# A change to a kernel

A Trainium2 kernel in raw Bass for eight cores. Each change is traced through the code before it is run; then its result is given, and at the end why.

## The inputs

From the reference program:

~~~python
kernel_name = 'mk_seq_postln_d1_jaxref_1024_f1c22a'
~~~

The reference program's inputs, by name, type and shape, before any split over the cores:

~~~text
L0_attn_src: float32 [2, 8192, 1024]
L0_attn_ln1_g: float32 [1024]
L0_attn_ln1_b: float32 [1024]
L0_attn_ln2_g: float32 [1024]
L0_attn_ln2_b: float32 [1024]
L0_attn_W1: float32 [1024, 4096]
L0_attn_b1: float32 [4096]
L0_attn_W2: float32 [4096, 1024]
L0_attn_b2: float32 [1024]
L0_ffn_Wg: float32 [8, 1024]
L0_ffn_bg: float32 [8]
L0_ffn_w1: float32 [8, 2048, 1024]
L0_ffn_w2: float32 [8, 1024, 1024]
~~~

## The kernel

This version passes the check below. Parts that the changes do not touch are left out, as marked.

~~~python
import numpy as np
import ml_dtypes
import concourse.bass as bass
import concourse.mybir as mybir
from concourse.bass_utils import run_bass_kernel_spmd
F32 = mybir.dt.float32
BF16 = mybir.dt.bfloat16
I32 = mybir.dt.int32
U32 = mybir.dt.uint32
AF = mybir.ActivationFunctionType
ALU = mybir.AluOpType
AX = mybir.AxisListType
NCORES = 8
T = 2048
HALO = 256
TH = T + 2 * HALO
D = 1024
DC = 8
H = 16
S = 8192
DFF = 4096
NHC = DFF // 128
NT = T // 128
NKT = TH // 128
NB = NT // 2
NU = NT * 8
E = 8
MDFF = 2048
LN_EPS = 1e-5
CAP = 640
CT = CAP // 128
CH = CAP // 2
NSLOT = E * CAP
ROW = 1088
BIG = 4096.0
W_CT = 512
W_F = 520
W_S = 528
W_T = 536
PRE = (0, 1, 2, 4, 6)
SBUF_BASE = 16512
SBUF_END = 229376 - 64
class Bump:
    def __init__(self, lo, hi):
        self.at, self.hi = lo, hi
    def take(self, nbytes):
        o = (self.at + 31) // 32 * 32
        self.at = o + nbytes
        assert self.at <= self.hi, (self.at, self.hi)
        return o
class Builder:
    def __init__(self):
        nc = self.nc = bass.Bass("TRN2", target_bir_lowering=False)
        assert nc.sbuf_base <= SBUF_BASE, nc.sbuf_base
        self.te, self.ve, self.se, self.sy, self.ge = nc.tensor, nc.vector, nc.scalar, nc.sync, nc.gpsimd
        self.n_own = 0
        self.r_slot = nc.gpsimd.to_reg(NSLOT - 1)
        self.r_tok = nc.gpsimd.to_reg(T - 1)
        self.dram()
        self.sbuf()
        self.sems()
        self.sp_attention()
        self.pool_attention()
# ... lines 64 to 72 left out
    def dram(self):
        nc = self.nc
        def ext(name, shape, dt=F32):
            return nc.dram_tensor(name, shape, dt, kind="ExternalInput").ap()
# ... lines 77 to 79 left out
        self.d_w2 = ext("w2", [DFF, D])
        self.d_b1T = ext("b1T", [128, NHC])
        self.d_rows = ext("rows", [5, D])
        self.d_bg = ext("bg", [1, E])
# ... lines 84 to 91 left out
        self.d_out = nc.dram_tensor("out", [T, D], F32, kind="ExternalOutput").ap()
        self.d_y = nc.dram_tensor("y_d", [T, D], F32, kind="Internal").ap()
        self.d_acc = nc.dram_tensor("acc_d", [T, D], F32, kind="Internal").ap()
        self.d_pw1 = nc.dram_tensor("pw1_d", [len(PRE), 128, DC, MDFF], BF16, kind="Internal").ap()
        self.d_pw2 = nc.dram_tensor("pw2_d", [len(PRE), 128, DC, D], BF16, kind="Internal").ap()
        self.d_xg = nc.dram_tensor("xg_d", [NSLOT, ROW // 2], I32, kind="Internal").ap()
    def sbuf(self):
        nc = self.nc
        def at(name, shape, dt, off):
            return nc.alloc_sbuf_tensor_at(name, shape, dt, offset=off).ap()
        cb = Bump(SBUF_BASE, SBUF_BASE + 4352)
        def con(name, shape, dt):
            n = int(np.prod(shape[1:])) * (2 if dt == BF16 else 4)
            return at(name, shape, dt, cb.take(n))
# ... lines 106 to 111 left out
        self.BG = con("bg_s", [128, E], F32)
        self.B1T = con("b1t_s", [128, NHC], F32)
        self.MISC = con("misc_s", [128, 48], F32)
        self.VONES = con("vones_s", [128, NKT], BF16)
# ... lines 116 to 125 left out
        self.ST = [con(f"st{k}_s", [128, 12], F32) for k in range(4)]
        self.MV = [con(f"mv{k}_s", [128, 2], F32) for k in range(4)]
        self.VE = [con(f"vee{k}_s", [128, 1], F32) for k in range(4)]
        self.RS = [con(f"rs{k}_s", [128, 1], F32) for k in range(4)]
        self.RD = [con(f"rd{k}_s", [128, 6], F32) for k in range(2)]
        g = self.G = {}
# ... lines 132 to 150 left out
        RO = W2O + 65536
        self.W1 = at("w1_s", [128, DC, DFF], BF16, W1O)
        self.W2 = at("w2_s", [128, NHC, D], BF16, W2O)
        nb = Bump(RO, SBUF_END)
        u01 = nb.take(2 * 4096)
# ... lines 156 to 160 left out
        RA = nb.at
# ... lines 162 to 165 left out
        x = Bump(W2O + 49152, W2O + 65536)
        self.ES = at("es", [128, 4, 1280], BF16, x.take(4 * 2560))
        self.TMP = at("tmpa", [128, 2, 384], F32, x.take(2 * 1536))
        self.ONESF = at("onesf_s", [1, 128], F32, x.take(512))
        self.IDENTF = at("identf_s", [128, 128], F32, x.take(512))
        b = Bump(RA, SBUF_END)
        u23 = b.take(2 * 4096)
        self.U = [at("u0", [128, D], F32, u01), at("u1", [128, D], F32, u01 + 4096),
                  at("u2", [128, D], F32, u23), at("u3", [128, D], F32, u23 + 4096)]
        self.HQ = at("hq", [128, NHC, 256], BF16, b.take(16384))
        self.UT = at("ut", [128, DC, 256], BF16, b.take(4096))
        self.G2 = at("g2_s", [128, D], F32, b.take(4096))
        self.B2F = at("b2f_s", [3, D], F32, u23 + 4096)
        self.B2R = at("b2r_s", [3, D], BF16, b.take(2048))
        self.B2L = at("b2l_s", [128, D], F32, b.take(4096))
        self.SB = [at(f"sb{k}", [128, D], F32, b.take(4096)) for k in range(2)]
        self.HII = [at(f"hi{k}", [128, ROW // 2], I32, b.take(ROW * 2)) for k in range(2)]
        self.HI = [x.bitcast(BF16) for x in self.HII]
        self.LO = at("lo", [128, D], BF16, b.take(2048))
        self.HT = at("ht", [128, DC, 128], BF16, b.take(2048))
        self.W1E = [at(f"w1e{k}", [128, DC, MDFF], BF16, W1O + 32768 * k) for k in range(2)]
        self.W2E = [at(f"w2e{k}", [128, DC, D], BF16, W2O + 16384 * k) for k in range(2)]
        w = Bump(W2O + 32768, W2O + 65536)
        self.XT = [at(f"xt{k}", [128, DC, CAP], BF16, w.take(DC * CAP * 2)) for k in range(2)]
        self.AB = at("ab", [128, DC, CAP], BF16, w.take(DC * CAP * 2))
        c = Bump(RO, SBUF_END)
        self.XGI = [at(f"xgs{k}", [128, CT, ROW // 2], I32, c.take(CT * ROW * 2)) for k in range(2)]
        self.GA = [at(f"ga{k}", [128, D], F32, c.take(4096)) for k in range(8)]
        self.OS = [at(f"os{k}", [128, D], F32, c.take(4096)) for k in range(3)]
        self.SG = [at(f"sg{k}", [128, CAP], BF16, c.take(CAP * 2)) for k in range(2)]
        self.XGS = [x.bitcast(BF16) for x in self.XGI]
        self.XGF = [x.bitcast(F32) for x in self.XGI]
        f = Bump(RO, SBUF_END)
        self.FX = at("fx", [128, 4, D], BF16, f.take(8192))
        self.FY = at("fy", [128, 4, D], F32, f.take(16384))
        self.FXT = at("fxt", [128, DC, 512], BF16, f.take(8192))
        self.FA = at("fa", [128, DC, 512], BF16, f.take(8192))
        self.FSG = at("fsg", [128, 512], BF16, f.take(1024))
        self.FO = at("fo", [128, D], F32, f.take(4096))
        self.PS = nc.alloc_psum_tensor("ps", [128, 8, 512], F32).ap()
        self.PSB = self.PS.bitcast(BF16)
    def sems(self):
        sem = self.nc.alloc_semaphore
        self.c_key = [sem(f"c_key{k}") for k in range(7)]
        self.c_row = [sem(f"c_row{k}") for k in range(6)]
        self.c_ident, self.c_const, self.c_ffc, self.c_b2, self.c_g2 = (
            sem("c_" + x) for x in ("ident", "const", "ffc", "b2", "g2"))
        self.c_w1, self.c_w2, self.c_init = sem("c_w1"), sem("c_w2"), sem("c_init")
        self.c_y = [sem(f"c_y{k}") for k in range(3)]
        self.c_u = [sem(f"c_u{k}") for k in range(4)]
        self.c_acc = [sem(f"c_acc{k}") for k in range(4)]
        self.c_res = [sem(f"c_res{k}") for k in range(2)]
        self.c_sc = [sem(f"c_sc{k}") for k in range(2)]
        self.c_pw = [sem(f"c_pw{k}") for k in range(len(PRE))]
        self.c_e1 = [sem(f"c_e1{k}") for k in range(2)]
        self.c_e2 = [sem(f"c_e2{k}") for k in range(2)]
        self.c_d1 = [sem(f"c_d1{k}") for k in range(2)]
        self.c_d2 = [sem(f"c_d2{k}") for k in range(2)]
        self.c_xg = [sem(f"c_xg{k}") for k in range(2)]
        self.c_ga = [sem(f"c_ga{k}") for k in range(8)]
        self.c_gs = [sem(f"c_gs{k}") for k in range(8)]
        self.c_os = [sem(f"c_os{k}") for k in range(3)]
        self.v_own = sem("v_own")
        self.t_max, self.v_max = sem("t_max"), sem("v_max")
        self.t_s4, self.t_s, self.s_p, self.v_mask, self.t_pv = (
            sem(x) for x in ("t_s4", "t_s", "s_p", "v_mask", "t_pv"))
        self.v_div, self.v_y, self.p_val = sem("v_div"), sem("v_y"), sem("p_val")
        self.v_var = [sem(f"v_var{k}") for k in range(3)]
        self.p_rs = [sem(f"p_rs{k}") for k in range(3)]
        self.v_u, self.s_ub, self.t_ut, self.s_ut = (sem(x) for x in ("v_u", "s_ub", "t_ut", "s_ut"))
        self.v_hii, self.v_b2, self.p_res = sem("v_hii"), sem("v_b2"), sem("p_res")
        self.t_h, self.s_h, self.t_ff, self.t_q = (sem(x) for x in ("t_h", "s_h", "t_ff", "t_q"))
        self.v_ff, self.v_res, self.v_x = sem("v_ff"), sem("v_res"), sem("v_x")
        self.s_hi, self.v_lo, self.t_hi, self.s_hiT, self.t_gh, self.t_lo, self.s_loT, self.t_g = (
            sem(x) for x in ("s_hi", "v_lo", "t_hi", "s_hiT", "t_gh", "t_lo", "s_loT", "t_g"))
        self.v_df, self.s_ex, self.v_ind, self.t_cnt, self.v_cum, self.v_slot = (
            sem(x) for x in ("v_df", "s_ex", "v_ind", "t_cnt", "v_cum", "v_slot"))
        self.v_flag, self.p_zero = sem("v_flag"), sem("p_zero")
        self.t_xt, self.s_xt, self.v_xt = sem("t_xt"), sem("s_xt"), sem("v_xt")
        self.t_gate, self.t_up, self.s_silu, self.v_ab, self.t_o = (
            sem(x) for x in ("t_gate", "t_up", "s_silu", "v_ab", "t_o"))
        self.v_acc, self.v_mvar, self.p_mrs, self.v_out = (sem(x) for x in ("v_acc", "v_mvar", "p_mrs", "v_out"))
    def own(self, ins):
        self.n_own += 1
        ins.then_inc(self.v_own, 1)
        self.ve.wait_ge(self.v_own, self.n_own)
    def preload_set(self, name):
        from concourse.hw_specs import get_activation_tables
        names = list(get_activation_tables(self.nc.m.arch).keys())
        self.se.add_instruction(mybir.InstLoadActFuncSet(
            name=self.nc.get_next_instruction_name(), act_func_set_id=names.index(name),
            ins=[], outs=[]))
    def stats(self, k, src, var_ready):
        ve = self.ve
        ve.bn_stats(self.ST[k][:, 0:6], src[:, 0:512])
        self.own(ve.bn_stats(self.ST[k][:, 6:12], src[:, 512:1024]))
        self.own(ve.bn_aggr(self.MV[k], self.ST[k]))
        ve.tensor_scalar_add(self.VE[k], self.MV[k][:, 1:2], LN_EPS).then_inc(var_ready, 1)
    def rstd(self, k, ready):
        self.ge.tensor_tensor(self.RS[k], self.VE[k], self.MH, ALU.pow).then_inc(ready, 1)
    def sp_attention(self):
        sy = self.sy
        sy.dma_start(out=self.IDENT, in_=self.d_ident).then_inc(self.c_ident, 16)
        sy.dma_start(out=self.VONES, in_=self.d_vones).then_inc(self.c_const, 16)
        sy.dma_start(out=self.TRI, in_=self.d_tri).then_inc(self.c_const, 16)
# ... lines 271 to 291 left out
    def load_row(self, kt):
        self.sy.dma_start(out=self.SF[:, kt % 6],
                          in_=self.d_srcP[128 * kt:128 * kt + 128, :]).then_inc(self.c_row[kt % 6], 16)
    def load_u(self, t):
        sy = self.sy
        sy.wait_ge(self.c_y[t % 3], 16 * (t // 3 + 1))
        sy.dma_start(out=self.U[t % 4], in_=self.d_y[128 * t:128 * t + 128, :]).then_inc(self.c_u[t % 4], 16)
    def pool_attention(self):
        ge = self.ge
# ... lines 301 to 309 left out
        for i in range(NT):
            if i + 5 < NKT:
                if i >= 2:
                    ge.wait_ge(self.t_pv, 8 * (i - 1))
                self.build_v(i + 5)
            if i >= 1 and i + 6 < NKT:
                ge.wait_ge(self.t_s, 8 * i)
                self.load_key(i + 6)
# ... lines 318 to 325 left out
    def load_key(self, kt):
        self.ge.dma_start(out=self.SRCB[:, kt % 7], in_=self.d_srcTB[kt]).then_inc(self.c_key[kt % 7], 16)
    def build_v(self, kt):
        ge, sl = self.ge, kt % 7
        ge.wait_ge(self.c_row[kt % 6], 16 * (kt // 6 + 1))
        ge.tensor_copy(self.VTOK[:, sl, :, 64:65], self.VONES[:, kt:kt + 1].unsqueeze(1).broadcast_to([128, H, 1]))
        ge.tensor_copy(self.VTOK[:, sl, :, 0:64],
                       self.SF[:, kt % 6].rearrange("p (h d) -> p h d", h=H)).then_inc(self.p_val, 1)
    def load_w(self, i):
        if i < 8:
            r = self.d_w1.rearrange("(c p) n -> p c n", p=128)
            self.ge.dma_start(out=self.W1[:, i, :], in_=r[:, i, :]).then_inc(self.c_w1, 16)
        else:
            j = 4 * (i - 8)
            r = self.d_w2.rearrange("(c p) n -> p c n", p=128)
            self.ge.dma_start(out=self.W2[:, j:j + 4, :], in_=r[:, j:j + 4, :]).then_inc(self.c_w2, 16)
    def act_attention(self):
        se = self.se
        self.preload_set("exp_and_others")
        se.wait_ge(self.v_max, 4)
        for n in range(NU):
            b0 = 3 * (n % 2)
            se.wait_ge(self.t_s, n + 1)
            if n >= 4:
                se.wait_ge(self.t_pv, n - 3)
            src = bass.AP(self.PS.tensor, self.PS.offset + 512 * b0, [[4096, 128], [896, 2], [1, 640]])
            se.activation(self.ES[:, n % 4, :].rearrange("p (h k) -> p h k", h=2), src, AF.Exp,
                          bias=self.NEGM).then_inc(self.s_p, 1)
    def pe_attention(self):
        te, PS = self.te, self.PS
# ... lines 356 to 371 left out
        te, PS = self.te, self.PS
# ... lines 373 to 390 left out
    def pe_values(self, n):
        te, PS = self.te, self.PS
        i, hp = divmod(n, 8)
        g = 3 * i + hp // 3
        if hp == 0:
            te.wait_ge(self.p_val, i + 5)
        if hp % 3 == 0 and g >= 2:
            te.wait_ge(self.v_div, g - 1)
        te.wait_ge(self.v_mask, n + 1)
# ... lines 400 to 406 left out
    def dve_attention(self):
        ve, PS = self.ve, self.PS
# ... lines 409 to 422 left out
        for n in range(NU + 4):
            if 1 <= n < NU + 1:
                self.dve_mask(n - 1)
            if n >= 4 and n % 8 in (6, 1, 3):
                self.dve_divide(n - 4)
            if n == NU - 12:
# ... lines 429 to 436 left out
    def dve_mask(self, n):
        tri = self.TRI.unsqueeze(1).broadcast_to([128, 2, 2, 128])
        e = bass.AP(self.ES.tensor, self.ES.offset + (n % 4) * 1280, [[5120, 128], [640, 2], [512, 2], [1, 128]])
        self.ve.wait_ge(self.s_p, n + 1)
        self.ve.tensor_mul(e, e, tri).then_inc(self.v_mask, 1)
    def dve_divide(self, n):
        ve = self.ve
# ... lines 444 to 457 left out
    def affine(self, t):
        ve, k, u = self.ve, t % 2, self.U[t % 4]
        self.own(ve.scalar_tensor_tensor(u, u, self.MV[k][:, 0:1], self.G1, ALU.subtract, ALU.mult))
        ve.wait_ge(self.p_rs[0], t + 1)
        ve.scalar_tensor_tensor(u, u, self.RS[k], self.B1, ALU.mult, ALU.add).then_inc(self.v_u, 1)
    def sp_ffn(self):
        sy = self.sy
        self.attention_done(sy)
        self.rows_stored(sy)
        sy.dma_start(out=self.B2F, in_=self.d_rows[4:5, :].broadcast_to([3, D])).then_inc(self.c_b2, 16)
# ... lines 468 to 485 left out
    def attention_done(self, eng):
        eng.wait_ge(self.t_pv, NU)
        eng.wait_ge(self.s_p, NU)
        eng.wait_ge(self.v_y, 3 * NT)
        eng.wait_ge(self.v_u, 2)
    def rows_stored(self, eng):
        for t in range(NT - 3, NT):
            eng.wait_ge(self.c_y[t % 3], 16 * (t // 3 + 1))
    def load_res(self, t):
        self.sy.dma_start(out=self.SB[t % 2], in_=self.d_srcP[HALO + 128 * t:HALO + 128 * t + 128, :]
                          ).then_inc(self.c_res[t % 2], 16)
    def sp_post(self, t):
        sy = self.sy
        sy.wait_ge(self.v_x, t + 1)
        sy.dma_start(out=self.d_acc[128 * t:128 * t + 128, :], in_=self.U[t % 4]).then_inc(self.c_acc[t % 4], 16)
        if t + 2 < NT:
            sy.wait_ge(self.v_res, t + 1)
            self.load_res(t + 2)
    def pool_ffn(self):
        ge = self.ge
# ... lines 506 to 532 left out
    def pool_res(self, t):
        ge = self.ge
        ge.wait_ge(self.c_res[t % 2], 16 * (t // 2 + 1))
        ge.tensor_add(self.SB[t % 2], self.SB[t % 2], self.B2L).then_inc(self.p_res, 1)
    def pool_prep(self, t):
        self.ge.wait_ge(self.v_var[0], t + 1)
        self.rstd(t % 2, self.p_rs[0])
    def pool_post(self, t):
        ge = self.ge
        ge.wait_ge(self.v_var[1], t + 1)
        self.rstd(2 + t % 2, self.p_rs[1])
        ge.wait_ge(self.v_var[2], t + 1)
        self.rstd(2 + t % 2, self.p_rs[2])
        if t + 2 < NT:
            self.pool_res(t + 2)
    def precast(self, n):
        x, part = divmod(n, 3)
        if part < 2:
            lo = 4 * part
            out = self.d_pw1[x][:, lo:lo + 4, :]
            in_ = self.d_mw1[PRE[x]].rearrange("(c p) n -> p c n", p=128)[:, lo:lo + 4, :]
        else:
            out, in_ = self.d_pw2[x], self.d_mw2[PRE[x]].rearrange("(c p) n -> p c n", p=128)
        self.ge.dma_start(out=out, in_=in_).then_inc(self.c_pw[x], 16)
    def scatter(self, t):
        ge = self.ge
        ge.wait_ge(self.v_slot, t + 1)
        ge.wait_ge(self.s_hi, t + 1)
        ge.wait_ge(self.c_init, 16)
        for a in range(2):
            ge.indirect_dma_start(
                out=self.d_xg, out_offset=bass.IndirectOffsetOnAxis(ap=self.SI[t % 2][:, a:a + 1], axis=0),
                in_=self.HII[t % 2], in_offset=None, bounds_check=self.r_slot, oob_is_err=False
            ).then_inc(self.c_sc[t % 2], 16)
    def act_ffn(self):
        se = self.se
        self.attention_done(se)
        for t in (0, 1):
            self.act_cast(t)
            self.act_ut(t)
        se.wait_ge(self.v_hii, 3)
        se.wait_ge(self.c_ffc, 112)
        se.dma_start(out=self.d_xg.rearrange("(t p) c -> p t c", p=128),
                     in_=self.HII[1].unsqueeze(1).broadcast_to([128, NSLOT // 128, ROW // 2])
                     ).then_inc(self.c_init, 16)
        for b in range(NB):
            pa, pb, ta = 2 * b - 2, 2 * b - 1, 2 * b
            for hc in range(NHC):
                n = b * NHC + hc
                se.wait_ge(self.t_h, n + 1)
                se.activation(self.HQ[:, hc, :], self.PS[:, n % 2, 0:256], AF.Relu,
                              bias=self.B1T[:, hc:hc + 1]).then_inc(self.s_h, 1)
                if b == 0:
                    continue
                if hc == 1:
                    self.act_hiT(pa)
                if hc == 4:
                    self.act_loT(pa)
                if hc == 7:
                    self.act_gate(pa)
                if hc == 12:
                    self.act_hi(pb)
                if hc == 14:
                    self.act_hiT(pb)
                if hc == 17:
                    self.act_loT(pb)
                if hc == 20:
                    self.act_gate(pb)
            if b + 1 < NB:
                self.act_cast(ta + 2)
                se.wait_ge(self.t_h, NHC * (b + 1))
                self.act_ut(ta + 2)
                self.act_cast(ta + 3)
                self.act_ut(ta + 3)
            self.act_hi(ta)
        self.act_hiT(NT - 2)
        self.act_loT(NT - 2)
        self.act_gate(NT - 2)
        self.act_hi(NT - 1)
# ... lines 612 to 614 left out
    def act_cast(self, t):
        se = self.se
        se.wait_ge(self.v_u, t + 1)
        if t > 0:
            se.wait_ge(self.t_ut, t)
        se.copy(self.UBF, self.U[t % 4]).then_inc(self.s_ub, 1)
    def act_ut(self, t):
        se, c = self.se, 128 * (t % 2)
        se.wait_ge(self.t_ut, t + 1)
        se.copy(self.UT[:, :, c:c + 128],
                self.PSB[:, 3, :].rearrange("p (c n) -> p c n", c=DC)).then_inc(self.s_ut, 1)
    def act_hi(self, t):
        se = self.se
        se.wait_ge(self.v_x, t + 1)
        if t >= 2:
            se.wait_ge(self.c_sc[t % 2], 32 * ((t - 2) // 2 + 1))
        if t % 2:
            se.wait_ge(self.c_init, 16)
        se.copy(self.HI[t % 2][:, 0:D], self.U[t % 4]).then_inc(self.s_hi, 1)
    def act_hiT(self, t):
        se = self.se
        se.wait_ge(self.t_hi, t + 1)
        if t > 0:
            se.wait_ge(self.t_g, t)
        se.copy(self.HT, self.PSB[:, 3, :].rearrange("p (c n) -> p c n", c=DC)).then_inc(self.s_hiT, 1)
    def act_loT(self, t):
        se = self.se
        se.wait_ge(self.t_lo, t + 1)
        se.wait_ge(self.t_gh, t + 1)
        se.copy(self.HT, self.PSB[:, 3, :].rearrange("p (c n) -> p c n", c=DC)).then_inc(self.s_loT, 1)
    def act_gate(self, t):
        self.se.wait_ge(self.v_df, t + 1)
        self.se.activation(self.G["ex"], self.G["df"], AF.Exp).then_inc(self.s_ex, 1)
    def pe_ffn(self):
        te, PS = self.te, self.PS
        self.attention_done(te)
        for t in (0, 1):
            te.wait_ge(self.s_ub, t + 1)
            if t == 1:
                te.wait_ge(self.s_ut, 1)
            self.pe_turn(self.UBF, self.t_ut)
        te.wait_ge(self.c_w1, 128)
        for b in range(NB):
            pa, pb, ta, tb = 2 * b - 2, 2 * b - 1, 2 * b, 2 * b + 1
            te.wait_ge(self.s_ut, tb + 1)
            for hc in range(NHC):
                n = b * NHC + hc
                if n >= 2:
                    te.wait_ge(self.s_h, n - 1)
                for dc in range(DC):
                    mm = te.matmul(PS[:, n % 2, 0:256], self.W1[:, dc, 128 * hc:128 * hc + 128], self.UT[:, dc, :],
                                   start=(dc == 0), stop=(dc == DC - 1))
                mm.then_inc(self.t_h, 1)
                if b == 0:
                    continue
                if hc == 1:
                    self.pe_hi(pa)
                if hc == 4:
                    self.pe_lo(pa)
                if hc == 7:
                    self.pe_gate(pa)
                if hc == 12:
                    self.pe_count(pa)
                if hc == 14:
                    self.pe_hi(pb)
                if hc == 17:
                    self.pe_lo(pb)
                if hc == 20:
                    self.pe_gate(pb)
                if hc == 24:
                    self.pe_count(pb)
            te.wait_ge(self.c_w2, 128)
            te.wait_ge(self.v_b2, 1)
            for k, t in enumerate((ta, tb)):
                if t >= 2:
                    te.wait_ge(self.v_ff, t - 1)
                for hf in range(2):
                    te.matmul(PS[:, 4 + 2 * k + hf, :], self.ONESB[0:3, :], self.B2R[:, 512 * hf:512 * hf + 512],
                              start=True, stop=False)
                for hc in range(NHC):
                    te.wait_ge(self.s_h, b * NHC + hc + 1)
                    for hf in range(2):
                        mm = te.matmul(PS[:, 4 + 2 * k + hf, :], self.HQ[:, hc, 128 * k:128 * k + 128],
                                       self.W2[:, hc, 512 * hf:512 * hf + 512], start=False, stop=(hc == NHC - 1))
                    if t == NT - 1 and hc in (7, 15):
                        mm.then_inc(self.t_q, 1)
                    if k == 0 and b + 1 < NB and hc in (8, 22):
                        x = ta + 2 if hc == 8 else ta + 3
                        te.wait_ge(self.s_ub, x + 1)
                        if hc == 8 and b > 0:
                            te.wait_ge(self.s_loT, pb + 1)
                        else:
                            te.wait_ge(self.s_ut, x)
                        self.pe_turn(self.UBF, self.t_ut)
                    if t == NT - 1 and hc == 25:
                        self.pe_hi(ta)
                    if t == NT - 1 and hc == 28:
                        self.pe_lo(ta)
                mm.then_inc(self.t_ff, 1)
        self.pe_gate(NT - 2)
        self.pe_count(NT - 2)
        self.pe_hi(NT - 1)
        self.pe_lo(NT - 1)
        self.pe_gate(NT - 1)
        self.pe_count(NT - 1)
    def pe_turn(self, src, done):
        for dc in range(DC):
            mm = self.te.matmul(self.PSB[:, 3, 128 * dc:128 * dc + 128], src[:, 128 * dc:128 * dc + 128], self.IDENT,
                                is_transpose=True, start=True, stop=True)
        mm.then_inc(done, 1)
    def pe_hi(self, t):
        te = self.te
        te.wait_ge(self.s_hi, t + 1)
        if t > 0:
            te.wait_ge(self.s_loT, t)
        if t + 2 < NT:
            te.wait_ge(self.s_ut, min(t // 2 * 2 + 4, NT))
        self.pe_turn(self.HI[t % 2], self.t_hi)
    def pe_lo(self, t):
        te = self.te
        te.wait_ge(self.s_hiT, t + 1)
        if t > 0:
            te.wait_ge(self.v_cum, t)
        for dc in range(DC):
            mm = te.matmul(self.PS[:, 2, 0:16], self.HT[:, dc, :], self.WGC[:, dc, :], start=(dc == 0), stop=False)
        mm.then_inc(self.t_gh, 1)
        te.wait_ge(self.v_lo, t + 1)
        self.pe_turn(self.LO, self.t_lo)
    def pe_gate(self, t):
        te = self.te
        te.wait_ge(self.s_loT, t + 1)
        for dc in range(DC):
            mm = te.matmul(self.PS[:, 2, 0:8], self.HT[:, dc, :], self.WGC[:, dc, 0:8], start=False,
                           stop=(dc == DC - 1))
        mm.then_inc(self.t_g, 1)
    def pe_count(self, t):
        te = self.te
        te.wait_ge(self.v_ind, t + 1)
        te.matmul(self.PS[:, 2, 16:24], self.SUT, self.G["ind"], start=True, stop=True)
        te.matmul(self.PS[:, 2, 24:32], self.ONESB, self.G["ind"], start=False, stop=True,
                  skip_group_check=True).then_inc(self.t_cnt, 1)
    def dve_ffn(self):
        ve = self.ve
# ... lines 758 to 768 left out
        for k in range(3):
            self.own(ve.tensor_copy(lo, self.B2F))
            m = self.MISC[0:3, 16 + k:17 + k]
            if k == 0:
                ve.tensor_scalar(self.B2R, lo, m, None, ALU.mult)
            else:
                ve.scalar_tensor_tensor(self.B2R, lo, m, self.B2R, ALU.mult, ALU.add)
# ... lines 776 to 780 left out
        for b in range(NB):
            pa, pb, ta = 2 * b - 2, 2 * b - 1, 2 * b
            if b > 0:
                self.dve_post(pb)
                self.dve_gate(pa)
                self.dve_count(pa)
                self.dve_lo(pb)
                self.dve_gate(pb)
            if b + 1 < NB:
                self.dve_prep(ta + 2)
            if b > 0:
                self.dve_count(pb)
            if b + 1 < NB:
                self.dve_prep(ta + 3)
# ... lines 795 to 802 left out
    def dve_prep(self, t):
        self.ve.wait_ge(self.c_u[t % 4], 16 * (t // 4 + 1))
        self.stats(t % 2, self.U[t % 4], self.v_var[0])
        self.affine(t)
    def dve_post(self, t):
        ve = self.ve
# ... lines 809 to 811 left out
        ve.wait_ge(self.s_ub, t + 1)
        ve.tensor_add(u, u, self.PS[:, b:b + 2, :].rearrange("p b n -> p (b n)")).then_inc(self.v_ff, 1)
        ve.wait_ge(self.v_ff, t + 1)
        self.stats(k, u, self.v_var[1])
        self.own(ve.scalar_tensor_tensor(u, u, self.MV[k][:, 0:1], self.G2, ALU.subtract, ALU.mult))
        ve.wait_ge(self.p_rs[1], t + 1)
        ve.wait_ge(self.p_res, t + 1)
        ve.scalar_tensor_tensor(u, u, self.RS[k], self.SB[t % 2], ALU.mult, ALU.add).then_inc(self.v_res, 1)
        ve.wait_ge(self.v_res, t + 1)
        self.stats(k, u, self.v_var[2])
        ve.wait_ge(self.p_rs[2], t + 1)
        ve.tensor_scalar(u, u, self.MV[k][:, 0:1], self.RS[k], ALU.subtract, ALU.mult).then_inc(self.v_x, 1)
    def dve_lo(self, t):
        ve = self.ve
        ve.wait_ge(self.s_hi, t + 1)
        if t > 0:
            ve.wait_ge(self.t_lo, t)
        ve.tensor_sub(self.LO, self.U[t % 4], self.HI[t % 2][:, 0:D]).then_inc(self.v_lo, 1)
    def dve_gate(self, t):
        ve, g, PS = self.ve, self.G, self.PS
# ... lines 832 to 841 left out
        ve.tensor_tensor(g["mm"][:, 0:1], g["ixf"][:, 0:1], g["ixf"][:, 1:2], ALU.min)
        self.own(ve.tensor_tensor(g["mm"][:, 1:2], g["ixf"][:, 0:1], g["ixf"][:, 1:2], ALU.max))
# ... lines 844 to 852 left out
        ve.tensor_scalar(hii[:, W_F:W_F + 16].rearrange("p (a e) -> p a e", a=2), g["ohm"],
                         self.MISC[:, 32 + t:33 + t], BIG, ALU.mult, ALU.add)
        ve.tensor_scalar(hii[:, W_T:W_T + 1], self.MISC[:, 32 + t:33 + t], BIG, None, ALU.add)
        ve.wait_ge(self.s_ex, t + 1)
        self.own(ve.tensor_scalar_add(g["df"], g["ex"], 1.0))
# ... lines 858 to 862 left out
    def dve_count(self, t):
        ve, g, PS = self.ve, self.G, self.PS
        ve.wait_ge(self.t_cnt, t + 1)
        self.own(ve.tensor_add(g["sl"], PS[:, 2, 16:24], self.BASEC))
        ve.tensor_add(self.BASEC, PS[:, 2, 24:32], self.BASEC).then_inc(self.v_cum, 1)
        self.own(ve.tensor_mul(g["so"], g["oh"], g["sl"].unsqueeze(1).broadcast_to([128, 2, E])))
        self.own(ve.tensor_reduce(g["sf"], g["so"], AX.X, ALU.add))
        ve.tensor_copy(self.SI[t % 2], g["sf"]).then_inc(self.v_slot, 1)
    def moe(self):
        nc, ve, g = self.nc, self.ve, self.G
        self.preload_set("silu_and_others")
        sy = self.sy
        sy.wait_ge(self.t_h, NB * NHC)
        for e in (0, 1):
            self.sp_w1e(e)
# ... lines 878 to 883 left out
        self.own(ve.tensor_reduce(g["df"], g["sl"], AX.X, ALU.max))
        ve.tensor_scalar(self.FLAG, g["df"], float(CAP), None, ALU.is_gt).then_inc(self.v_flag, 1)
        for eng in (self.te, ve, self.se, sy, self.ge):
            eng.wait_ge(self.v_flag, 1)
# ... lines 888 to 904 left out
    def ffn_done(self, eng):
        eng.wait_ge(self.t_ff, NT)
        eng.wait_ge(self.v_cum, NT)
        eng.wait_ge(self.s_loT, NT)
        for k in range(2):
            eng.wait_ge(self.c_sc[k], 16 * NT)
        for k in range(4):
            eng.wait_ge(self.c_acc[k], 4 * NT)
    def sp_w1e(self, e):
        x = PRE.index(e)
        self.sy.wait_ge(self.c_pw[x], 48)
        self.sy.dma_start(out=self.W1E[e % 2], in_=self.d_pw1[x]).then_inc(self.c_e1[e % 2], 16)
    def sp_w2e(self, e):
        self.sy.dma_start(out=self.W2E[e % 2], in_=self.d_pw2[PRE.index(e)]).then_inc(self.c_e2[e % 2], 16)
    def sp_experts(self):
        sy = self.sy
        self.ffn_done(sy)
        self.load_xg(0)
        self.load_xg(1)
        for e in range(2, E):
            if e in PRE:
                sy.wait_ge(self.t_up, DC * (e - 1))
                self.sp_w1e(e)
                sy.wait_ge(self.t_o, CT * (e - 1))
                self.sp_w2e(e)
            sy.wait_ge(self.t_xt, CT * (e - 1))
            sy.wait_ge(self.v_acc, CT * (e - 1))
            for gi in range(CT * (e - 2), CT * (e - 1)):
                sy.wait_ge(self.c_gs[gi % 8], 16 * (gi // 8 + 1))
                sy.wait_ge(self.c_os[gi % 3], 16 * (gi // 3 + 1))
            self.load_xg(e)
    def load_xg(self, e):
        self.sy.dma_start(
            out=self.XGI[e % 2], in_=self.d_xg[CAP * e:CAP * e + CAP, :].rearrange("(t p) c -> p t c", p=128)
        ).then_inc(self.c_xg[e % 2], 16)
    def pool_experts(self):
        ge = self.ge
        self.ffn_done(ge)
        for k in range(8):
            ge.memset(self.GA[k], 0.0).then_inc(self.p_zero, 1)
        ge.wait_ge(self.p_zero, 8)
        for e in range(E):
            k = e % 2
            ge.wait_ge(self.c_xg[k], 16 * (e // 2 + 1))
            for t in range(CT):
                gi = CT * e + t
                if e >= 1:
                    p = CT * (e - 1) + t
                    if t == 0:
                        for x in range(p, p + CT):
                            ge.wait_ge(self.c_gs[x % 8], 16 * (x // 8 + 1))
                if gi >= 8:
                    ge.wait_ge(self.v_out, gi - 7)
                ge.indirect_dma_start(
                    out=self.GA[gi % 8], out_offset=None, in_=self.d_acc,
                    in_offset=bass.IndirectOffsetOnAxis(ap=self.XGI[k][:, t, W_T:W_T + 1], axis=0),
                    bounds_check=self.r_tok, oob_is_err=False).then_inc(self.c_ga[gi % 8], 16)
            if 1 <= e < E - 1 and e + 1 not in PRE:
                ge.wait_ge(self.t_o, CT * e)
                ge.dma_start(out=self.W2E[1 - k], in_=self.d_mw2[e + 1].rearrange("(c p) n -> p c n", p=128)
                             ).then_inc(self.c_d2[1 - k], 16)
            load = e + 2 < E and e + 2 not in PRE
            for t in range(CT):
                gi = CT * e + t
                ge.wait_ge(self.v_mvar, gi + 1)
                self.rstd(gi % 4, self.p_mrs)
                ge.wait_ge(self.v_acc, gi + 1)
                ge.indirect_dma_start(
                    out=self.d_acc,
                    out_offset=bass.IndirectOffsetOnAxis(ap=self.XGI[k][:, t, W_F + e:W_F + e + 1], axis=0),
                    in_=self.GA[gi % 8], in_offset=None, bounds_check=self.r_tok, oob_is_err=False
                ).then_inc(self.c_gs[gi % 8], 16)
                if load and t < 4:
                    if t == 0:
                        ge.wait_ge(self.t_up, DC * (e + 1))
                    ge.dma_start(
                        out=self.W1E[k][:, 2 * t:2 * t + 2, :],
                        in_=self.d_mw1[e + 2].rearrange("(c p) n -> p c n", p=128)[:, 2 * t:2 * t + 2, :]
                    ).then_inc(self.c_d1[k], 16)
                if t > 0:
                    self.pool_out(gi - 1)
            self.pool_out(CT * e + CT - 1)
        for k in range(3):
            ge.wait_ge(self.c_os[k], 16 * len(range(k, E * CT, 3)))
        for k in range(8):
            ge.wait_ge(self.c_gs[k], 16 * len(range(k, E * CT, 8)))
    def pool_out(self, gi):
        ge, (e, t) = self.ge, divmod(gi, CT)
        ge.wait_ge(self.v_out, gi + 1)
        ge.indirect_dma_start(
            out=self.d_out,
            out_offset=bass.IndirectOffsetOnAxis(ap=self.XGI[e % 2][:, t, W_S + e:W_S + e + 1], axis=0),
            in_=self.OS[gi % 3], in_offset=None, bounds_check=self.r_tok, oob_is_err=False
        ).then_inc(self.c_os[gi % 3], 16)
    def pe_experts(self):
        te, PS = self.te, self.PS
        self.ffn_done(te)
        na = nb = 0
        for t in range(CT):
            if t == 2:
                te.wait_ge(self.s_xt, 1)
            if t == 3:
                te.wait_ge(self.v_xt, 1)
            if t == 4:
                te.wait_ge(self.s_xt, 2)
            self.pe_xt(0, t, nb)
            nb += 1
        for e in range(E):
            k = e % 2
            self.wait_w1(e)
            te.wait_ge(self.s_xt, 3 + CT * e)
            te.wait_ge(self.v_xt, 2)
            for j in range(DC):
                n = DC * e + j
                ba, bb = 2 * (na % 2), 4 + 2 * (nb % 2)
                na, nb = na + 1, nb + 1
                if j >= 2:
                    te.wait_ge(self.s_silu, n - 1)
                elif e >= 1:
                    te.wait_ge(self.v_acc, CT * e - 1 + j)
                for dc in range(DC):
                    for x in range(2):
                        mm = te.matmul(PS[:, ba + x, 0:CH], self.W1E[k][:, dc, 128 * j:128 * j + 128],
                                       self.XT[k][:, dc, CH * x:CH * x + CH], start=(dc == 0), stop=(dc == DC - 1))
                mm.then_inc(self.t_gate, 1)
                if j >= 2:
                    te.wait_ge(self.v_ab, n - 1)
                for dc in range(DC):
                    for x in range(2):
                        mm = te.matmul(PS[:, bb + x, 0:CH], self.W1E[k][:, dc, 1024 + 128 * j:1024 + 128 * j + 128],
                                       self.XT[k][:, dc, CH * x:CH * x + CH], start=(dc == 0), stop=(dc == DC - 1))
                mm.then_inc(self.t_up, 1)
            self.wait_w2(e)
            for t in range(CT):
                gi = CT * e + t
                ba = 2 * (na % 2)
                na += 1
                if t < 2:
                    te.wait_ge(self.s_silu, DC * e + 7 + t)
                else:
                    te.wait_ge(self.v_acc, gi - 1)
                for f in range(DC):
                    te.wait_ge(self.v_ab, DC * e + f + 1)
                    for hf in range(2):
                        mm = te.matmul(PS[:, ba + hf, :], self.AB[:, f, 128 * t:128 * t + 128],
                                       self.W2E[k][:, f, 512 * hf:512 * hf + 512], start=(f == 0), stop=(f == DC - 1))
                mm.then_inc(self.t_o, 1)
                if e + 1 < E:
                    if t < 2:
                        te.wait_ge(self.v_ab, DC * e + 7 + t)
                    else:
                        te.wait_ge(self.s_xt, 3 + CT * e + t - 1)
                    self.pe_xt(e + 1, t, nb)
                    nb += 1
    def wait_w1(self, e):
        if e in PRE:
            self.te.wait_ge(self.c_e1[e % 2], 16 * len([x for x in PRE if x <= e and x % 2 == e % 2]))
        else:
            self.te.wait_ge(self.c_d1[e % 2], 64 * len([x for x in range(e + 1) if x not in PRE and x % 2 == e % 2]))
    def wait_w2(self, e):
        if e in PRE:
            self.te.wait_ge(self.c_e2[e % 2], 16 * len([x for x in PRE if x <= e and x % 2 == e % 2]))
        else:
            self.te.wait_ge(self.c_d2[e % 2], 16 * len([x for x in range(e + 1) if x not in PRE and x % 2 == e % 2]))
    def pe_xt(self, e, t, nb):
        te, bank = self.te, 4 + 2 * (nb % 2)
        te.wait_ge(self.c_xg[e % 2], 16 * (e // 2 + 1))
        if t == 0 and e >= 2:
            te.wait_ge(self.t_up, DC * (e - 1))
        for dc in range(DC):
            mm = te.matmul(self.PSB[:, bank, 128 * dc:128 * dc + 128], self.XGS[e % 2][:, t, 128 * dc:128 * dc + 128],
                           self.IDENT, is_transpose=True, start=True, stop=True)
        mm.then_inc(self.t_xt, 1)
    def act_experts(self):
        se = self.se
# ... lines 1080 to 1097 left out
                for t in range(CT):
                    self.act_xt(e + 1, t, nb)
                    nb += 1
    def act_xt(self, e, t, nb):
        self.se.wait_ge(self.t_xt, CT * e + t + 1)
        self.se.copy(self.XT[e % 2][:, :, 128 * t:128 * t + 128],
                     self.PSB[:, 4 + 2 * (nb % 2), :].rearrange("p (c n) -> p c n", c=DC)).then_inc(self.s_xt, 1)
    def dve_experts(self):
        ve, PS = self.ve, self.PS
        self.ffn_done(ve)
        for t in (1, 3):
            ve.wait_ge(self.t_xt, t + 1)
            ve.tensor_copy(self.XT[0][:, :, 128 * t:128 * t + 128],
                           self.PSB[:, 6, :].rearrange("p (c n) -> p c n", c=DC)).then_inc(self.v_xt, 1)
        na, nb = 0, CT
        for e in range(E):
            k = e % 2
            for j in range(DC):
                n = DC * e + j
                bb = 4 + 2 * (nb % 2)
                na, nb = na + 1, nb + 1
                ve.wait_ge(self.s_silu, n + 1)
                ve.wait_ge(self.t_up, n + 1)
                if j == 0 and e >= 1:
                    ve.wait_ge(self.t_o, CT * e)
                ve.tensor_mul(self.AB[:, j, :].rearrange("p (x n) -> p x n", x=2),
                              self.SG[n % 2].rearrange("p (x n) -> p x n", x=2),
                              PS[:, bb:bb + 2, 0:CH]).then_inc(self.v_ab, 1)
            for t in range(CT):
                gi = CT * e + t
                ba, ga, q = 2 * (na % 2), self.GA[gi % 8], gi % 4
                na, nb = na + 1, nb + (e + 1 < E)
                ve.wait_ge(self.t_o, gi + 1)
                ve.wait_ge(self.c_ga[gi % 8], 16 * (gi // 8 + 1))
                ve.scalar_tensor_tensor(
                    ga, PS[:, ba:ba + 2, :].rearrange("p b n -> p (b n)"), self.XGF[k][:, t, W_CT + e:W_CT + e + 1], ga,
                    ALU.mult, ALU.add).then_inc(self.v_acc, 1)
                ve.wait_ge(self.v_acc, gi + 1)
                self.stats(q, ga, self.v_mvar)
                if t > 0:
                    self.dve_out(gi - 1)
            self.dve_out(CT * e + CT - 1)
    def dve_out(self, gi):
        ve, q = self.ve, gi % 4
        ve.wait_ge(self.p_mrs, gi + 1)
        if gi >= 3:
            ve.wait_ge(self.c_os[gi % 3], 16 * (gi // 3))
        ve.tensor_scalar(self.OS[gi % 3], self.GA[gi % 8], self.MV[q][:, 0:1], self.RS[q],
                         ALU.subtract, ALU.mult).then_inc(self.v_out, 1)
    def sem_dense(self):
        sem = self.nc.alloc_semaphore
        self.f_ld, self.f_st = sem("f_ld"), sem("f_st")
        self.f_tx, self.f_sx, self.f_th, self.f_ss, self.f_va, self.f_to, self.f_vy = (
            sem(x) for x in ("f_tx", "f_sx", "f_th", "f_ss", "f_va", "f_to", "f_vy"))
        self.f_var, self.f_rs, self.f_vo = sem("f_var"), sem("f_rs"), sem("f_vo")
    def pool_dense(self):
        ge = self.ge
        self.ffn_done(ge)
        ge.wait_ge(self.t_h, NB * NHC)
        for k in range(2):
            ge.wait_ge(self.c_e1[k], 16)
            ge.wait_ge(self.c_e2[k], 16)
        n = 0
        for c in range(4):
            rows = self.d_acc[512 * c:512 * c + 512, :].rearrange("(t p) n -> p t n", p=128)
            if c > 0:
                ge.wait_ge(self.f_to, 32 * c)
                ge.wait_ge(self.f_vo, 4 * c)
                ge.wait_ge(self.f_st, 64 * c)
            ge.dma_start(out=self.FX, in_=rows).then_inc(self.f_ld, 16)
            n += 1
            ge.wait_ge(self.f_ld, 16 * n)
            ge.dma_start(out=self.FY, in_=rows).then_inc(self.f_ld, 16)
            n += 1
            ge.wait_ge(self.f_ld, 16 * n)
            for e in range(E):
# ... lines 1174 to 1187 left out
    def pe_dense(self):
        te, PS = self.te, self.PS
        self.ffn_done(te)
        for c in range(4):
            te.wait_ge(self.f_ld, 16 * (18 * c + 2))
            for t in range(4):
                if c or t:
                    te.wait_ge(self.f_sx, 4 * c + t)
                for dc in range(DC):
                    mm = te.matmul(self.PSB[:, 0, 128 * dc:128 * dc + 128], self.FX[:, t, 128 * dc:128 * dc + 128],
                                   self.IDENT, is_transpose=True, start=True, stop=True)
                mm.then_inc(self.f_tx, 1)
            te.wait_ge(self.f_sx, 4 * c + 4)
            for e in range(E):
# ... lines 1202 to 1205 left out
                for j in range(DC):
                    if j:
                        te.wait_ge(self.f_va, DC * ce + j)
                    for x in range(2):
                        for dc in range(DC):
                            mm = te.matmul(PS[:, x, :], self.W1E[0][:, dc, 1024 * x + 128 * j:1024 * x + 128 * j + 128],
                                           self.FXT[:, dc, :], start=(dc == 0), stop=(dc == DC - 1))
                    mm.then_inc(self.f_th, 1)
                te.wait_ge(self.f_va, DC * ce + DC)
# ... lines 1215 to 1224 left out
        se = self.se
# ... lines 1226 to 1238 left out
    def dve_dense(self):
        ve, PS = self.ve, self.PS
        self.ffn_done(ve)
        for c in range(4):
# ... lines 1243 to 1256 left out
            for t in range(4):
# ... lines 1258 to 1260 left out
                if c or t:
                    ve.wait_ge(self.f_st, 16 * (4 * c + t))
                ve.tensor_scalar(self.FO, y, self.MV[0][:, 0:1], self.RS[0], ALU.subtract,
                                 ALU.mult).then_inc(self.f_vo, 1)
    def sp_dense(self):
        sy = self.sy
        self.ffn_done(sy)
        for n in range(16):
            sy.wait_ge(self.f_vo, n + 1)
            sy.dma_start(out=self.d_out[128 * n:128 * n + 128, :], in_=self.FO).then_inc(self.f_st, 16)
        sy.wait_ge(self.f_st, 256)
_NC_CACHE = {}
def get_nc():
    if "nc" not in _NC_CACHE:
        _NC_CACHE["nc"] = Builder().nc
    return _NC_CACHE["nc"]
def make_inputs(core, X):
# ... lines 1278 to 1285 left out
    vones = inside.reshape(NKT, 128).T.astype(np.float32).astype(bf)
    k = np.arange(128)[:, None]
    q = np.arange(128)[None, :]
    tri = np.stack([(k >= q), (k <= q)], axis=1).astype(np.float32).astype(bf)
    misc = np.zeros((128, 48), np.float32)
    misc[:, 0:16] = np.tile(np.arange(8), 2)[None, :]
    misc[0:3, 16:19] = np.eye(3)
    misc[:, 24:32] = (np.arange(8) * CAP)[None, :]
    misc[:, 32:48] = np.arange(16)[None, :] * 128 + np.arange(128)[:, None] - BIG
    f = lambda n: np.asarray(X[n], np.float32)
    return {
# ... lines 1297 to 1299 left out
        "w2": np.ascontiguousarray(f("L0_attn_W2")),
        "b1T": np.ascontiguousarray(f("L0_attn_b1").reshape(NHC, 128).T),
        "rows": np.stack([f("L0_attn_ln1_g"), f("L0_attn_ln1_b"), f("L0_attn_ln2_g"), f("L0_attn_ln2_b"),
                          f("L0_attn_b2")]),
# ... lines 1304 to 1313 left out
def kernel(**inputs):
    nc = get_nc()
    in_maps = [make_inputs(c, inputs) for c in range(NCORES)]
    res = run_bass_kernel_spmd(nc, in_maps, core_ids=list(range(NCORES)))
    out = np.empty((2, S, D), np.float32)
    for c in range(NCORES):
        b, t0 = c // 4, 2048 * (c % 4)
        out[b, t0:t0 + T] = np.asarray(res.results[c]["out"])
    return out
~~~

## The check

Each version is built for the chip and then run in the instruction-level simulator with its race detector on. The run must end, and the outputs must be finite and agree with the reference within bounds. A version can fail by a data race, a semaphore race, a deadlock, NaN or inf, wrong values, a read of memory that it has not written, or a refusal by the build. The simulator fills memory that was never written with NaN and refuses most reads of bytes that still belong to an earlier tile.

## Change 1, to the kernel above

~~~diff
--- before.py
+++ after.py
@@ -32,6 +32,8 @@
 CH = CAP // 2
 NSLOT = E * CAP
 ROW = 1088
+NOS = 4
+HBANK = (4, 5, 0, 1)
 BIG = 4096.0
 W_CT = 512
 W_F = 520
@@ -191,7 +193,7 @@
         c = Bump(RO, SBUF_END)
         self.XGI = [at(f"xgs{k}", [128, CT, ROW // 2], I32, c.take(CT * ROW * 2)) for k in range(2)]
         self.GA = [at(f"ga{k}", [128, D], F32, c.take(4096)) for k in range(8)]
-        self.OS = [at(f"os{k}", [128, D], F32, c.take(4096)) for k in range(3)]
+        self.OS = [at(f"os{k}", [128, D], F32, c.take(4096)) for k in range(NOS)]
         self.SG = [at(f"sg{k}", [128, CAP], BF16, c.take(CAP * 2)) for k in range(2)]
         self.XGS = [x.bitcast(BF16) for x in self.XGI]
         self.XGF = [x.bitcast(F32) for x in self.XGI]
@@ -224,7 +226,7 @@
         self.c_xg = [sem(f"c_xg{k}") for k in range(2)]
         self.c_ga = [sem(f"c_ga{k}") for k in range(8)]
         self.c_gs = [sem(f"c_gs{k}") for k in range(8)]
-        self.c_os = [sem(f"c_os{k}") for k in range(3)]
+        self.c_os = [sem(f"c_os{k}") for k in range(NOS)]
         self.v_own = sem("v_own")
         self.t_max, self.v_max = sem("t_max"), sem("v_max")
         self.t_s4, self.t_s, self.s_p, self.v_mask, self.t_pv = (
@@ -580,7 +582,7 @@
             for hc in range(NHC):
                 n = b * NHC + hc
                 se.wait_ge(self.t_h, n + 1)
-                se.activation(self.HQ[:, hc, :], self.PS[:, n % 2, 0:256], AF.Relu,
+                se.activation(self.HQ[:, hc, :], self.PS[:, HBANK[n % 4], 0:256], AF.Relu,
                               bias=self.B1T[:, hc:hc + 1]).then_inc(self.s_h, 1)
                 if b == 0:
                     continue
@@ -659,10 +661,12 @@
             te.wait_ge(self.s_ut, tb + 1)
             for hc in range(NHC):
                 n = b * NHC + hc
-                if n >= 2:
-                    te.wait_ge(self.s_h, n - 1)
+                if n >= 4:
+                    te.wait_ge(self.s_h, n - 3)
+                if hc == 0 and b > 0:
+                    te.wait_ge(self.v_ff, pb)
                 for dc in range(DC):
-                    mm = te.matmul(PS[:, n % 2, 0:256], self.W1[:, dc, 128 * hc:128 * hc + 128], self.UT[:, dc, :],
+                    mm = te.matmul(PS[:, HBANK[n % 4], 0:256], self.W1[:, dc, 128 * hc:128 * hc + 128], self.UT[:, dc, :],
                                    start=(dc == 0), stop=(dc == DC - 1))
                 mm.then_inc(self.t_h, 1)
                 if b == 0:
@@ -688,6 +692,8 @@
             for k, t in enumerate((ta, tb)):
                 if t >= 2:
                     te.wait_ge(self.v_ff, t - 1)
+                if k == 0:
+                    te.wait_ge(self.s_h, b * NHC + NHC - 2)
                 for hf in range(2):
                     te.matmul(PS[:, 4 + 2 * k + hf, :], self.ONESB[0:3, :], self.B2R[:, 512 * hf:512 * hf + 512],
                               start=True, stop=False)
@@ -931,7 +937,7 @@
             sy.wait_ge(self.v_acc, CT * (e - 1))
             for gi in range(CT * (e - 2), CT * (e - 1)):
                 sy.wait_ge(self.c_gs[gi % 8], 16 * (gi // 8 + 1))
-                sy.wait_ge(self.c_os[gi % 3], 16 * (gi // 3 + 1))
+                sy.wait_ge(self.c_os[gi % NOS], 16 * (gi // NOS + 1))
             self.load_xg(e)
     def load_xg(self, e):
         self.sy.dma_start(
@@ -959,6 +965,8 @@
                     out=self.GA[gi % 8], out_offset=None, in_=self.d_acc,
                     in_offset=bass.IndirectOffsetOnAxis(ap=self.XGI[k][:, t, W_T:W_T + 1], axis=0),
                     bounds_check=self.r_tok, oob_is_err=False).then_inc(self.c_ga[gi % 8], 16)
+            if e >= 1:
+                self.pool_out(CT * e - 1)
             if 1 <= e < E - 1 and e + 1 not in PRE:
                 ge.wait_ge(self.t_o, CT * e)
                 ge.dma_start(out=self.W2E[1 - k], in_=self.d_mw2[e + 1].rearrange("(c p) n -> p c n", p=128)
@@ -983,9 +991,9 @@
                     ).then_inc(self.c_d1[k], 16)
                 if t > 0:
                     self.pool_out(gi - 1)
-            self.pool_out(CT * e + CT - 1)
-        for k in range(3):
-            ge.wait_ge(self.c_os[k], 16 * len(range(k, E * CT, 3)))
+        self.pool_out(CT * E - 1)
+        for k in range(NOS):
+            ge.wait_ge(self.c_os[k], 16 * len(range(k, E * CT, NOS)))
         for k in range(8):
             ge.wait_ge(self.c_gs[k], 16 * len(range(k, E * CT, 8)))
     def pool_out(self, gi):
@@ -994,8 +1002,8 @@
         ge.indirect_dma_start(
             out=self.d_out,
             out_offset=bass.IndirectOffsetOnAxis(ap=self.XGI[e % 2][:, t, W_S + e:W_S + e + 1], axis=0),
-            in_=self.OS[gi % 3], in_offset=None, bounds_check=self.r_tok, oob_is_err=False
-        ).then_inc(self.c_os[gi % 3], 16)
+            in_=self.OS[gi % NOS], in_offset=None, bounds_check=self.r_tok, oob_is_err=False
+        ).then_inc(self.c_os[gi % NOS], 16)
     def pe_experts(self):
         te, PS = self.te, self.PS
         self.ffn_done(te)
@@ -1123,6 +1131,8 @@
                 ve.tensor_mul(self.AB[:, j, :].rearrange("p (x n) -> p x n", x=2),
                               self.SG[n % 2].rearrange("p (x n) -> p x n", x=2),
                               PS[:, bb:bb + 2, 0:CH]).then_inc(self.v_ab, 1)
+                if j == 0 and e >= 1:
+                    self.dve_out(CT * e - 1)
             for t in range(CT):
                 gi = CT * e + t
                 ba, ga, q = 2 * (na % 2), self.GA[gi % 8], gi % 4
@@ -1136,13 +1146,13 @@
                 self.stats(q, ga, self.v_mvar)
                 if t > 0:
                     self.dve_out(gi - 1)
-            self.dve_out(CT * e + CT - 1)
+        self.dve_out(CT * E - 1)
     def dve_out(self, gi):
         ve, q = self.ve, gi % 4
         ve.wait_ge(self.p_mrs, gi + 1)
-        if gi >= 3:
-            ve.wait_ge(self.c_os[gi % 3], 16 * (gi // 3))
-        ve.tensor_scalar(self.OS[gi % 3], self.GA[gi % 8], self.MV[q][:, 0:1], self.RS[q],
+        if gi >= NOS:
+            ve.wait_ge(self.c_os[gi % NOS], 16 * (gi // NOS))
+        ve.tensor_scalar(self.OS[gi % NOS], self.GA[gi % 8], self.MV[q][:, 0:1], self.RS[q],
                          ALU.subtract, ALU.mult).then_inc(self.v_out, 1)
     def sem_dense(self):
         sem = self.nc.alloc_semaphore
~~~

### Trace

1. Hunks in diff order.
 - Constants `NOS = 4`, `HBANK = (4, 5, 0, 1)`.
 - `OS` and `c_os` grow from 3 to 4; `SG` moves up 4096 bytes.
 - `act_ffn` reads hidden bank `HBANK[n % 4]`.
 - `pe_ffn` writes that bank; waits become `s_h >= n - 3` and, at `hc == 0`, `v_ff >= pb`.
 - The second FFN layer, `k == 0`, gains `s_h >= b*NHC + 30`.
 - `sp_experts`, `pool_out`, `dve_out` and the closing waits use `NOS`.
 - `pool_out(CT*e-1)` moves behind the gathers of expert e; the last tile goes after the loop.
 - `dve_out(CT*e-1)` moves behind the j = 0 `tensor_mul` of expert e; the last goes after the loop.

2. Space. From RO: XGI 2 x 5 x 2176 = 21760, GA 32768, OS 16384, SG 2560, total 73472. RO's value is left out. The FFN layout over the same range prints u01 8192 plus 55552 from `b` (u23 8192, HQ 16384, UT 4096, G2 4096, B2R 2048, B2L 4096, SB 8192, HII 4352, LO 2048, HT 2048), which is 63744 before the left-out takes. G1, B1 and UBF have no printed place and would add 10240, giving 73984. If W1 starts right after the constants, RO is 20864 + 131072 = 151936 and 77376 bytes remain. Nothing printed shows an overflow; the exact margin depends on unseen lines.

3. Do moved SG and new OS[3] meet live FFN data? On that layout they could lie over HII, LO and HT. HII's last readers are the scatters, covered by `eng.wait_ge(self.c_sc[k], 16 * NT)`. LO's last reader is `pe_turn(self.LO, ...)`, which precedes `t_lo` and hence `s_loT >= NT`. HT's last reader is `pe_gate(NT - 1)`, before `pe_count(NT - 1)`, hence covered by `v_cum >= NT`. SB and B2L feed `dve_post`, whose result leads to `c_acc`. `ffn_done` therefore covers these overlays wherever the boundary falls; `act_experts`' own opening is left out.

4. Hidden-bank rotation. n = 0..3 use banks 4, 5, 0, 1; n = 4 returns to 4 and waits `s_h >= 1`, the ACT read of n = 0. At n = 32, bank 4 was last used at n = 28 and the wait is `s_h >= 29`. At n = 255, bank 1 follows n = 251 and waits 252. NHC = 32 is a multiple of 4, so `hc` fixes the bank. ACT uses the same index after `t_h >= n + 1`.

5. Can hc = 0 or 1 of block b overwrite banks 4, 5 before DVE adds the second-layer result? That result belongs to k = 0, tile pa = 2b-2. DVE increments `v_ff` per tile in its `tensor_add`, so tile pa gives `v_ff` = 2b-1 = pb. For b = 1 the wait is 1 (tile 0); for b = 7 it is 13 (tile 12). It stands before the hc = 0 matmul, so hc = 1 follows it too. Tile pb uses banks 6, 7, which the rotation avoids. The bank choice in `dve_post` is left out; PE's `4 + 2 * k + hf` fixes the producer's side.

6. Opposite direction: the bias matmul starts on banks 4, 5 for tile ta. The last hidden uses are hc = 28 (bank 4) and hc = 29 (bank 5). ACT has read both at `s_h` = 32b + 30, exactly `b * NHC + NHC - 2`. hc = 30 and 31 sit in 0 and 1. The Trainium skill's PSUM page says `first_mm` clears the bits of the whole bank on the quadrants written; here no earlier group in that bank is open or unread.

7. First block against attention. Exp reads through bank 5, since b0 is 0 or 3 and the pattern spans 896 + 640 = 1536 columns, three banks. `attention_done(te)` waits `s_p >= NU` and `v_y >= 3 * NT`, so those reads are over before n = 0 writes bank 4. `pe_scores` and `pe_values` are partly left out.

8. Do the new PE waits form a cycle? `v_ff >= pb` needs `dve_post(pa)`, whose producers were issued by PE in block b-1. PE at hc = 1 already waits through `pe_hi(pa)` for `s_hi`, which needs `v_x` of pa, later in the same `dve_post`. ACT runs `act_hi(pa)` at the end of block b-1, before needing `t_h` of block b. The `s_h` wait needs ACT to pass `act_gate(pb)` at hc = 20, hence `dve_gate(pb)`; PE issued `pe_gate(pb)` and all hidden matmuls beforehand. No edge returns to the waiting PE instruction.

9. PE may now lead ACT by four. Is bank 3, bank 2 or HT guarded only by the old depth of two? `pe_hi` waits `s_loT` and `s_ut`; `pe_lo` waits `s_hiT` and `v_cum`; `act_hiT` waits `t_g`; `act_loT` waits `t_gh`. Each transfer has its own semaphore. HQ is rewritten only after `t_h` of the new block, later in PE order than the second-layer reads; the Trainium skill's TensorE page says matmuls complete in program order.

10. OS ring. gi = 0..3 use fresh slots; gi = 4 waits `c_os[0] >= 16`; gi = 39 waits `c_os[3] >= 144`. DVE writes a slot only after its previous store, and `pool_out` follows `v_out`, so each `c_os[k]` has one DMA in flight. The final value is 160 = 16 x 10, matching `range(k, 40, 4)`.

11. Moved DVE output at e = 1: `dve_out(4)` follows the mul of n = 8. It waits `p_mrs >= 5`, supplied by Pool at e = 0, t = 4. It reads MV[0], RS[0], GA[4]; the next write of statistics slot 0 is gi = 8, later on DVE, and Pool's rstd(8) needs `v_mvar >= 9`. So the statistics remain intact.

12. Could an early gather replace GA[4]? Expert 1's gathers are gi = 5..9, slots 5, 6, 7, 0, 1; slot 4 returns at gi = 12, which waits `v_out >= 5`. In general the gather at t = 4 waits for index 5e-4, while the deferred tile is 5e-1; earlier ones were output in expert e-1. No gather of expert e waits on the deferred output 5e-1. Scatters reading GA are closed by the `c_gs` waits at t = 0.

13. Moved Pool store. `pool_out(5e-1)` blocks Pool until DVE's j = 0 of expert e. That needs gate and up products, whose W1 loads were issued in iteration e-2 or by SP, and XT made during e-1. W2 of expert e was issued in iteration e-1. None sits behind the block in Pool's queue.

14. Does SP then close a cycle? `load_xg(2)` needs `c_os` of gi = 0..4, and gi = 4 stores in iteration 1, after DVE's j = 0 of expert 1. PE needs `c_xg` of expert 2 only in `pe_xt(2, t, nb)`, in expert 1's output phase. XG 1 was loaded up front. A middle trip, `load_xg(5)`, needs gi = 15..19; tile 19 stores during expert 4's first product, before `pe_xt(5, ...)`. The same waits keep XGI[e % 2] intact for the late store's index.

15. End: at e = 7 Pool stores 38 in the loop and 39 after it; DVE likewise outputs 39 after its loop, following rstd(39). All 40 are emitted once. `act_experts` is partly left out and could only matter through a wait that is not visible.

16. Forecast: the riskiest access is the hidden write into bank 4 at hc = 0, closed by `te.wait_ge(self.v_ff, pb)`, paired with the `s_h` wait before the bias matmul. The late output store is closed by `v_out` and the regrouped `c_os` waits. No fault was found; the residual doubt is space and unseen lines. A pass is expected.

Verdict before the run: it passes the check (chance of passing: 88 in 100).

### Result

The version passed the check. It also gave the right result on a Trainium2 chip.

## Why change 1 passed

A near version failed with a data race:

~~~text
PsumBankConflict: PSUM bank conflict (core 0): Activation READ(ps) and the earlier PE WRITE(ps) both use PSUM bank 0, partitions 0-31, and nothing orders them: the earlier instruction is PE instruction #2603 and engine Activation is only synchronized with PE instructions through #2587.
Prior Instruction I-5713 :  PE Matmult out=[dt.float32@ps_set+256:[[4096, 128], [1, 256]]] in=[dt.bfloat16@ut_118_set+1792:[[2048, 128], [1, 256]], dt.bfloat16@w1_s_101_set+28928:[[32768, 128], [1, 128]]] start_tensor_calc=False stop_tensor_calc=True tile_size=(128, 128) tile_position=(0, 0)  update:S[t_h]++1
[cut]
~~~

From that version to this one:

~~~diff
--- before.py
+++ after.py
@@ -34,4 +34,5 @@
 ROW = 1088
 NOS = 4
+HBANK = (4, 5, 0, 1)
 BIG = 4096.0
 W_CT = 512
@@ -582,5 +583,5 @@
                 n = b * NHC + hc
                 se.wait_ge(self.t_h, n + 1)
-                se.activation(self.HQ[:, hc, :], self.PS[:, n % 2, n // 2 % 2 * 256:n // 2 % 2 * 256 + 256], AF.Relu,
+                se.activation(self.HQ[:, hc, :], self.PS[:, HBANK[n % 4], 0:256], AF.Relu,
                               bias=self.B1T[:, hc:hc + 1]).then_inc(self.s_h, 1)
                 if b == 0:
@@ -663,7 +664,8 @@
                 if n >= 4:
                     te.wait_ge(self.s_h, n - 3)
-                c = n // 2 % 2 * 256
+                if hc == 0 and b > 0:
+                    te.wait_ge(self.v_ff, pb)
                 for dc in range(DC):
-                    mm = te.matmul(PS[:, n % 2, c:c + 256], self.W1[:, dc, 128 * hc:128 * hc + 128], self.UT[:, dc, :],
+                    mm = te.matmul(PS[:, HBANK[n % 4], 0:256], self.W1[:, dc, 128 * hc:128 * hc + 128], self.UT[:, dc, :],
                                    start=(dc == 0), stop=(dc == DC - 1))
                 mm.then_inc(self.t_h, 1)
@@ -691,4 +693,6 @@
                 if t >= 2:
                     te.wait_ge(self.v_ff, t - 1)
+                if k == 0:
+                    te.wait_ge(self.s_h, b * NHC + NHC - 2)
                 for hf in range(2):
                     te.matmul(PS[:, 4 + 2 * k + hf, :], self.ONESB[0:3, :], self.B2R[:, 512 * hf:512 * hf + 512],
~~~

The riskiest spot is the hidden-layer PSUM traffic, because PE may now run four groups ahead of ACT instead of two.

The near version also allowed a lead of four with `te.wait_ge(self.s_h, n - 3)`, but it used only banks 0 and 1: groups n and n + 2 took different 256-column halves of one bank. The message shows this. The PE write at `ps_set+256` reads `w1_s` at 28928 = 7 × 4096 + 256, the last matmul of hc = 2. ACT is ordered only through #2587, 16 matmuls (two groups) before #2603, so it is reading the hc = 0 group.

The deciding rule, from the message and the Trainium skill's PSUM page, is that two engines on one bank and quadrant need ordering even at disjoint columns.

`HBANK[n % 4]` gives each of four consecutive groups its own bank, so `s_h >= n - 3` is exactly the read of the bank's previous user, n - 4. Banks 4 and 5 are shared with the second layer. `te.wait_ge(self.v_ff, pb)` lets DVE's add of tile pa finish first, and `s_h >= b * NHC + NHC - 2` lets ACT's reads of hc = 28 and 29 finish before the bias matmuls.

The trace in hindsight. One clause of step 13 is too broad: Pool issues W2 in iteration e-1 only for experts 3, 5 and 7, while SP issues it through `sp_w2e` for 2, 4 and 6. The j = 0 `tensor_mul` also waits `t_o >= CT * e`, so what it needs is W2 of expert e-1. Neither load sits behind the block in Pool's queue, so the step's conclusion stands. Steps 4 to 6 decide it: bank rotation, `v_ff >= pb` (1 at b = 1, 13 at b = 7) and `s_h` = 32b + 30 recount correctly. Apart from that clause, steps 10 to 15 also hold: each OS slot serves ten tiles, and the postponed tile's store waits on nothing behind it in Pool's queue. Step 2's layout comparison assumes places for G1, B1 and UBF and a start for W1. Step 5 leaves DVE's bank choice unseen, step 7 rests on partly printed attention code, and step 15 on `act_experts`. The simulator pass settles the space and ordering doubts for the checker, and the chip run gave the right result.

To carry over. When a PSUM rotation is deepened, match each wait to the previous user of the whole bank, not of the columns, and where banks are borrowed from another phase check the hand-over in both directions.
